# A change to a kernel

A Trainium2 kernel in raw Bass. Each change is traced through the code before it is run; then its result is given, and at the end why.

## The kernel

This version passes the check below.

~~~python
from contextlib import ExitStack
import concourse.bass as bass
from concourse import mybir
P = 128
NODES = 6
HEADS = 4
FIRST_ROWS = 40
SLOTS = 2
LN_EPS = BN_EPS = 1e-5
def build_rec_head(nc, ids, item_mm, cates, item_emb, cate_emb, mm_w, mm_b, ln_g, ln_b, gnn_W, gnn_a,
                   se_w1, se_b1, se_w2, se_b2, bi_W, mlp_w1, mlp_b1, bn1_g, bn1_b, mlp_w2, mlp_b2,
                   bn2_g, bn2_b, mlp_w3, mlp_b3, out):
    fp32, int32 = mybir.dt.float32, mybir.dt.int32
    ALU, ACT, AX = mybir.AluOpType, mybir.ActivationFunctionType, mybir.AxisListType
    B, L = ids.shape[0], ids.shape[1] - 1
    ZERO_ROW = item_emb.shape[0] - 1
    D = item_emb.shape[1]
    CATES = cate_emb.shape[0]
    HD = D // HEADS
    TILES = B // P
    PAIRS = NODES * (NODES - 1) // 2
    KC = NODES + PAIRS
    H1, H2 = mlp_w1.shape[1], mlp_w2.shape[1]
    SE = se_w1.shape[1]
    REAL = NODES - 1
    SC = 2 * HEADS
    LAST = TILES // SLOTS - 1
    PAIR0 = [sum(NODES - 1 - a for a in range(i)) for i in range(NODES)]
    ctx = ExitStack()
    with ctx:
        def sb(name, shape, dt=fp32):
            return ctx.enter_context(nc.sbuf_tensor(name, shape, dt))
        def ps(name, width):
            return ctx.enter_context(nc.psum_tensor(name, [P, width], fp32))
        def sem(name):
            return ctx.enter_context(nc.semaphore(name))
        ident = sb("ident", [P, P])
        cate_no_i = sb("cate_no_i", [CATES, 1], int32)
        cate_no = sb("cate_no", [CATES, 1])
        cate_sb = sb("cate_sb", [CATES, D])
        mmw_sb = sb("mmw_sb", [P, D])
        mmb_bc = sb("mmb_bc", [P, D])
        lng_bc = sb("lng_bc", [P, D])
        lnb_bc = sb("lnb_bc", [P, D])
        gnn_sb = sb("gnn_sb", [P, HEADS, HD])
        a_bc = sb("a_bc", [P, HEADS, 2, HD])
        score_w = sb("score_w", [P, 2, HEADS])
        se1_raw = sb("se1_raw", [P, NODES, SE])
        se2_raw = sb("se2_raw", [P, SE, NODES])
        se1_w = sb("se1_w", [P, SE, NODES + 1])
        se2_w = sb("se2_w", [P, NODES, SE + 1])
        bi_sb = sb("bi_sb", [P, REAL, D])
        w1_sb = sb("w1_sb", [P, KC, H1])
        w2_sb = sb("w2_sb", [P, H1 // P, H2])
        bn1g_bc = sb("bn1g_bc", [P, H1])
        bias1_bc = sb("bias1_bc", [P, H1])
        bn2g_bc = sb("bn2g_bc", [P, H2])
        bias2_bc = sb("bias2_bc", [P, H2])
        w3_bc = sb("w3_bc", [P, H2])
        b3_bc = sb("b3_bc", [P, 1])
        ids_raw = sb("ids_raw", [P, SLOTS, L + 1], int32)
        ids_use = sb("ids_use", [P, SLOTS, L + 1], int32)
        is_pad = sb("is_pad", [P, SLOTS, L])
        count = sb("count", [P, SLOTS, 1])
        inv_count = sb("inv_count", [P, SLOTS, 1])
        mm_sb = sb("mm_sb", [P, SLOTS, D])
        cates_sb = sb("cates_sb", [CATES, SLOTS, 2, P], int32)
        rows = sb("rows", [P, SLOTS, L + 1, D])
        onehot = sb("onehot", [CATES, 2, P])
        mmT = sb("mmT", [P, P])
        ln_stats = sb("ln_stats", [P, 6])
        ln_mv = sb("ln_mv", [P, 2])
        ln_eps = sb("ln_eps", [P, 1])
        ln_std = sb("ln_std", [P, 1])
        ln_rstd = sb("ln_rstd", [P, 1])
        img_pre = sb("img_pre", [P, D])
        hist_sum = sb("hist_sum", [P, D])
        mix = sb("mix", [P, SLOTS, NODES, NODES, D])
        xT = sb("xT", [P, REAL, P])
        scores = sb("scores", [P, NODES, SC])
        e = sb("e", [P, NODES, NODES, HEADS])
        att = sb("att", [P, NODES, NODES, HEADS])
        e_max = sb("e_max", [P, NODES, HEADS])
        att_sum = sb("att_sum", [P, NODES, HEADS])
        elu_e = sb("elu_e", [P, NODES, D])
        g = sb("g", [P, NODES, D])
        z = sb("z", [P, 1, NODES + 1])
        wa = sb("wa", [P, 2, HEADS, HD])
        se_p1 = sb("se_p1", [P, SE, NODES + 1])
        se_h = sb("se_h", [P, 1, SE + 1])
        se_p2 = sb("se_p2", [P, NODES, SE + 1])
        se_a = sb("se_a", [P, NODES])
        se_e = sb("se_e", [P, NODES])
        se_d = sb("se_d", [P, NODES])
        s = sb("s", [P, NODES, D])
        gT = sb("gT", [P, NODES, P])
        sT = sb("sT", [P, NODES, P])
        pairT = sb("pairT", [P, PAIRS, P])
        h1 = sb("h1", [P, H1])
        h1T = sb("h1T", [P, H1 // P, P])
        h2w = sb("h2w", [P, H2])
        logits = sb("logits", [P, TILES])
        probs = sb("probs", [P, TILES])
        outT = sb("outT", [TILES, P])
        ps_x = ps("ps_x", 512)
        ps_cate = ps("ps_cate", 512)
        ps_h1 = ps("ps_h1", H1)
        ps_hp = ps("ps_hp", 1024)
        ps_gs = ps("ps_gs", 1536)
        ps_y = ps_x[:, D:2 * D]
        ATT = NODES * NODES * HEADS
        leaky = ps_cate[:, 0:ATT].rearrange("p (n m h) -> p n m h", n=NODES, m=NODES)
        att_inv = ps_cate[:, ATT:ATT + NODES * HEADS].rearrange("p (n h) -> p n h", n=NODES)
        gate = ps_cate[:, 2 * ATT:2 * ATT + NODES]
        v = ps_gs[:, 0:NODES * D].rearrange("p (n d) -> p n d", n=NODES)
        ps_h2 = ps_gs[:, 1024:1024 + H2]
        ps_sc = ps_hp[:, REAL * D:REAL * D + REAL * SC]
        ids_loaded = [sem(f"ids_loaded{j}") for j in range(SLOTS)]
        mm_loaded = [sem(f"mm_loaded{j}") for j in range(SLOTS)]
        cates_loaded = [sem(f"cates_loaded{j}") for j in range(SLOTS)]
        id_row_landed = [sem(f"id_row_landed{j}") for j in range(SLOTS)]
        rows_a_landed = [sem(f"rows_a_landed{j}") for j in range(SLOTS)]
        rows_b_landed = [sem(f"rows_b_landed{j}") for j in range(SLOTS)]
        gathers_begun = sem("gathers_begun")
        loads_begun = sem("loads_begun")
        small_loaded = sem("small_loaded")
        w1_loaded = sem("w1_loaded")
        out_stored = sem("out_stored")
        zeros_made = sem("zeros_made")
        ident_made = sem("ident_made")
        cate_no_made = sem("cate_no_made")
        prep_step = sem("prep_step")
        weights_ready = sem("weights_ready")
        pad_known = sem("pad_known")
        pad_counted = sem("pad_counted")
        count_ready = sem("count_ready")
        ids_ready = sem("ids_ready")
        onehot_ready = sem("onehot_ready")
        mmT_ready = sem("mmT_ready")
        mmT_copied = sem("mmT_copied")
        y_ready = sem("y_ready")
        stats_ready = sem("stats_ready")
        meanvar_ready = sem("meanvar_ready")
        std_ready = sem("std_ready")
        rstd_ready = sem("rstd_ready")
        centred = sem("centred")
        img_pre_ready = sem("img_pre_ready")
        img_ready = sem("img_ready")
        cate_rows_ready = sem("cate_rows_ready")
        cate_rows_copied = sem("cate_rows_copied")
        idimgT_ready = sem("idimgT_ready")
        idimgT_copied = sem("idimgT_copied")
        rows_a_summed = sem("rows_a_summed")
        rows_summed = sem("rows_summed")
        hist_ready = sem("hist_ready")
        histT_ready = sem("histT_ready")
        histT_copied = sem("histT_copied")
        hp_ready = sem("hp_ready")
        scores_copied = sem("scores_copied")
        e_summed = sem("e_summed")
        e_leaky = sem("e_leaky")
        e_max_ready = sem("e_max_ready")
        e_shifted = sem("e_shifted")
        att_exp_ready = sem("att_exp_ready")
        att_summed = sem("att_summed")
        att_inv_ready = sem("att_inv_ready")
        att_ready = sem("att_ready")
        mixed = sem("mixed")
        v_ready = sem("v_ready")
        negpart_ready = sem("negpart_ready")
        elu_exp_ready = sem("elu_exp_ready")
        g_ready = sem("g_ready")
        z_ready = sem("z_ready")
        se_p1_ready = sem("se_p1_ready")
        se_h_ready = sem("se_h_ready")
        se_p2_ready = sem("se_p2_ready")
        se_a_ready = sem("se_a_ready")
        se_e_ready = sem("se_e_ready")
        se_d_ready = sem("se_d_ready")
        gate_ready = sem("gate_ready")
        s_ready = sem("s_ready")
        gT_ready = sem("gT_ready")
        gT_copied = sem("gT_copied")
        sT_ready = sem("sT_ready")
        sT_copied = sem("sT_copied")
        bilinear_ready = sem("bilinear_ready")
        pairs_ready = [sem(f"pairs_ready{i}") for i in range(REAL)]
        h1_pre_ready = sem("h1_pre_ready")
        h1_ready = sem("h1_ready")
        h1T_ready = sem("h1T_ready")
        h1T_copied = sem("h1T_copied")
        h2_pre_ready = sem("h2_pre_ready")
        h2_ready = sem("h2_ready")
        h2_weighted = sem("h2_weighted")
        logits_ready = sem("logits_ready")
        probs_ready = sem("probs_ready")
        probsT_ready = sem("probsT_ready")
        outT_ready = sem("outT_ready")
        def value(eng, x):
            return x if isinstance(x, int) else eng.snap(x)
        def over_tiles(eng, tile):
            for j in range(SLOTS):
                tile(0, j, j == 0, False)
            with eng.Fori(1, LAST) as i:
                for j in range(SLOTS):
                    tile(i, j, False, False)
            for j in range(SLOTS):
                tile(LAST, j, False, True)
        def preceding(i, j):
            return (i, j - 1) if j else (i - 1, SLOTS - 1)
        def following(i, j):
            return (i, j + 1) if j + 1 < SLOTS else (i + 1, 0)
        small_loads = [
            (cate_sb[:], cate_emb),
            (mmw_sb[:], mm_w),
            (mmb_bc[:], mm_b.partition_broadcast(P)),
            (lng_bc[:], ln_g.partition_broadcast(P)),
            (lnb_bc[:], ln_b.partition_broadcast(P)),
            (gnn_sb[:], gnn_W.rearrange("h i o -> i h o")),
            (a_bc[:].rearrange("p h t o -> p (h t o)"),
             gnn_a.rearrange("h t one -> (h t one)").partition_broadcast(P)),
            (se1_raw[:].rearrange("p n k -> p (n k)"), se_w1.rearrange("n k -> (n k)").partition_broadcast(P)),
            (se2_raw[:].rearrange("p k n -> p (k n)"), se_w2.rearrange("k n -> (k n)").partition_broadcast(P)),
            (z[:, 0, 0:SE], se_b1.partition_broadcast(P)),
            (se_a[:], se_b2.partition_broadcast(P)),
            (bi_sb[:], bi_W.rearrange("n d e -> d n e")),
            (w2_sb[:], mlp_w2.rearrange("(k p) n -> p k n", p=P)),
            (bn1g_bc[:], bn1_g.partition_broadcast(P)),
            (bias1_bc[:], mlp_b1.partition_broadcast(P)),
            (h1[:], bn1_b.partition_broadcast(P)),
            (bn2g_bc[:], bn2_g.partition_broadcast(P)),
            (bias2_bc[:], mlp_b2.partition_broadcast(P)),
            (h2w[:], bn2_b.partition_broadcast(P)),
            (w3_bc[:], mlp_w3.rearrange("k one -> (k one)").partition_broadcast(P)),
            (b3_bc[:], mlp_b3.partition_broadcast(P)),
        ]
        block = ctx.enter_context(nc.Block())
        @block.sync
        def _(sp):
            def load_ids(row, j):
                sp.dma_start(ids_raw[:, j, :], ids[bass.ds(row, P), :]).then_inc(ids_loaded[j], 16)
            def load_mm(row, j):
                sp.dma_start(mm_sb[:, j, :], item_mm[bass.ds(row, P), :]).then_inc(mm_loaded[j], 16)
            def load_cates(row, j):
                sp.dma_start(cates_sb[:, j, :, :],
                             cates[:, bass.ds(row, P)].partition_broadcast(CATES)).then_inc(cates_loaded[j], 16)
            for j in range(SLOTS):
                load_ids(j * P, j)
            for j in range(SLOTS):
                load_mm(j * P, j)
                load_cates(j * P, j)
            with sp.Fori(0, LAST) as i:
                for j in range(SLOTS):
                    n = value(sp, SLOTS * i + j + 1)
                    row = value(sp, (SLOTS * (i + 1) + j) * P)
                    sp.wait_ge(ids_ready, n)
                    sp.sem_inc(loads_begun, 1)
                    load_ids(row, j)
                    sp.wait_ge(mmT_ready, n)
                    sp.sem_inc(loads_begun, 1)
                    load_mm(row, j)
                    sp.wait_ge(onehot_ready, n)
                    sp.sem_inc(loads_begun, 1)
                    load_cates(row, j)
            sp.wait_ge(outT_ready, 1)
            sp.dma_start(out.rearrange("(t p) -> t p", p=P), outT[:]).then_inc(out_stored, 16)
            sp.wait_ge(out_stored, 16)
        @block.gpsimd
        def _(pool):
            nc.gpsimd.memset(ident[:], 0.0).then_inc(zeros_made, 1)
            pool.wait_ge(zeros_made, 1)
            nc.gpsimd.affine_select(out=ident[:], in_=ident[:], compare_op=ALU.not_equal, fill=1.0, base=0,
                                    pattern=[[-1, P]], channel_multiplier=1).then_inc(ident_made, 1)
            nc.gpsimd.iota(cate_no_i[:], pattern=[[0, 1]], base=0, channel_multiplier=1).then_inc(cate_no_made, 1)
            def gather(dst, j, column):
                return nc.gpsimd.indirect_dma_start(
                    out=dst, out_offset=None, in_=item_emb,
                    in_offset=bass.IndirectOffsetOnAxis(ap=ids_use[:, j, column:column + 1], axis=0))
            def tile(i, j, first, last):
                pool.wait_ge(ids_ready, value(pool, SLOTS * i + j + 1))
                pool.sem_inc(gathers_begun, 1)
                gather(mix[:, j, 3, 0, :], j, 0).then_inc(id_row_landed[j], 16)
                for k in range(FIRST_ROWS):
                    gather(rows[:, j, k, :], j, 1 + k).then_inc(rows_a_landed[j], 16)
                for k in range(FIRST_ROWS, L):
                    gather(rows[:, j, k, :], j, 1 + k).then_inc(rows_b_landed[j], 16)
            over_tiles(pool, tile)
        @block.scalar
        def _(act):
            for dst, src in small_loads:
                act.dma_start(dst, src).then_inc(small_loaded, 16)
            act.dma_start(w1_sb[:], mlp_w1.rearrange("(k p) n -> p k n", p=P)).then_inc(w1_loaded, 16)
            act.wait_ge(weights_ready, 1)
            def early(i, j):
                n = value(act, SLOTS * i + j + 1)
                act.wait_ge(mmT_ready, n)
                nc.scalar.copy(mmT[:], ps_x[:, 0:P]).then_inc(mmT_copied, 1)
                act.wait_ge(cate_rows_ready, n)
                nc.scalar.copy(mix[:, j, 1:3, 0, :], ps_cate[:, 0:2 * D].rearrange("p (n d) -> p n d", n=2))
                nc.scalar.copy(xT[:, 0:2, :], ps_cate[:, 2 * D:4 * D].rearrange("p (n d) -> p n d", n=2)
                               ).then_inc(cate_rows_copied, 1)
                act.wait_ge(meanvar_ready, n)
                nc.scalar.activation(ln_std[:], ln_mv[:, 1:2], ACT.Sqrt, bias=ln_eps[:, 0:1]).then_inc(std_ready, 1)
                act.wait_ge(img_pre_ready, n)
                nc.scalar.activation(mix[:, j, 4, 0, :], img_pre[:], ACT.Gelu).then_inc(img_ready, 1)
                act.wait_ge(idimgT_ready, n)
                nc.scalar.copy(xT[:, 2:4, :], ps_x[:, 2 * P:4 * P].rearrange("p (n s) -> p n s", n=2)
                               ).then_inc(idimgT_copied, 1)
            def copy_h1T(i, j):
                n = value(act, SLOTS * i + j + 1)
                act.wait_ge(h1T_ready, n)
                nc.scalar.copy(h1T[:].rearrange("p k s -> p (k s)"), ps_gs[:, 0:H1]).then_inc(h1T_copied, 1)
            def second_layer(i, j):
                act.wait_ge(h2_pre_ready, value(act, SLOTS * i + j + 1))
                nc.scalar.activation(ps_h2, ps_h2, ACT.Gelu).then_inc(h2_ready, 1)
            def tile(i, j, first, last):
                n = value(act, SLOTS * i + j + 1)
                act.wait_ge(histT_ready, n)
                nc.scalar.copy(xT[:, 4, :], ps_x[:, 0:P]).then_inc(histT_copied, 1)
                if not first:
                    copy_h1T(*preceding(i, j))
                act.wait_ge(e_shifted, n)
                nc.scalar.activation(att[:], leaky, ACT.Exp).then_inc(att_exp_ready, 1)
                if not first:
                    second_layer(*preceding(i, j))
                act.wait_ge(v_ready, n)
                nc.scalar.activation(elu_e[:], v, ACT.Relu, scale=-1.0).then_inc(negpart_ready, 1)
                act.wait_ge(negpart_ready, n)
                nc.scalar.activation(elu_e[:], elu_e[:], ACT.Exp, scale=-1.0).then_inc(elu_exp_ready, 1)
                act.wait_ge(gT_ready, n)
                nc.scalar.copy(gT[:].rearrange("p n s -> p (n s)"), ps_gs[:, 0:NODES * P]).then_inc(gT_copied, 1)
                act.wait_ge(se_a_ready, n)
                nc.scalar.activation(se_e[:], se_a[:], ACT.Exp, scale=-1.0).then_inc(se_e_ready, 1)
                if not last or j + 1 < SLOTS:
                    early(*following(i, j))
                act.wait_ge(h1_pre_ready, n)
                nc.scalar.activation(h1[:], ps_h1[:], ACT.Gelu).then_inc(h1_ready, 1)
            early(0, 0)
            over_tiles(act, tile)
            copy_h1T(LAST, SLOTS - 1)
            second_layer(LAST, SLOTS - 1)
            act.wait_ge(logits_ready, TILES)
            nc.scalar.activation(probs[:], logits[:], ACT.Sigmoid, bias=b3_bc[:, 0:1]).then_inc(probs_ready, 1)
            act.wait_ge(probsT_ready, 1)
            nc.scalar.copy(outT[:], ps_x[0:TILES, 0:P]).then_inc(outT_ready, 1)
        @block.vector
        def _(dve):
            def make_ids(n, count_loaded, j):
                dve.wait_ge(ids_loaded[j], count_loaded)
                nc.vector.tensor_scalar(is_pad[:, j, :], ids_raw[:, j, 1:L + 1], 0.0, None, ALU.is_equal
                                        ).then_inc(pad_known, 1)
                nc.vector.tensor_copy(ids_use[:, j, 0:1], ids_raw[:, j, 0:1])
                dve.wait_ge(pad_known, n)
                nc.vector.tensor_reduce(count[:, j, :], is_pad[:, j, :], AX.X, ALU.add, negate=True
                                        ).then_inc(pad_counted, 1)
                nc.vector.scalar_tensor_tensor(ids_use[:, j, 1:L + 1], is_pad[:, j, :], float(ZERO_ROW),
                                               ids_raw[:, j, 1:L + 1], ALU.mult, ALU.add)
                dve.wait_ge(pad_counted, n)
                nc.vector.tensor_scalar(count[:, j, :], count[:, j, :], float(L), 1.0, ALU.add, ALU.max
                                        ).then_inc(count_ready, 1)
                dve.wait_ge(count_ready, n)
                nc.vector.reciprocal(inv_count[:, j, :], count[:, j, :]).then_inc(ids_ready, 1)
            for j in range(SLOTS):
                make_ids(j + 1, 16, j)
            nc.vector.memset(mix[:, :, 0, 0, :], 0.0)
            nc.vector.memset(scores[:, 0, :], 0.0)
            nc.vector.memset(se_h[:], 1.0)
            nc.vector.memset(ln_eps[:], LN_EPS)
            dve.wait_ge(cate_no_made, 1)
            nc.vector.tensor_copy(cate_no[:], cate_no_i[:])
            dve.wait_ge(small_loaded, 16 * len(small_loads))
            scale = float(1.0 / (1.0 + BN_EPS) ** 0.5)
            nc.vector.tensor_scalar(bn1g_bc[:], bn1g_bc[:], scale, None, ALU.mult)
            nc.vector.tensor_scalar(bn2g_bc[:], bn2g_bc[:], scale, None, ALU.mult)
            nc.vector.tensor_scalar(se1_w[:, :, 0:NODES], se1_raw[:].rearrange("p n k -> p k n"), 1.0 / D, None,
                                    ALU.mult)
            nc.vector.tensor_copy(se1_w[:, :, NODES], z[:, 0, 0:SE])
            nc.vector.tensor_copy(se2_w[:, :, 0:SE], se2_raw[:].rearrange("p k n -> p n k"))
            nc.vector.tensor_copy(se2_w[:, :, SE], se_a[:])
            for t in range(2):
                nc.vector.tensor_tensor(wa[:, t, :, :], gnn_sb[:], a_bc[:, :, t, :], ALU.mult).then_inc(prep_step, 1)
            dve.wait_ge(prep_step, 2)
            nc.vector.memset(z[:], 1.0)
            for t in range(2):
                nc.vector.tensor_reduce(score_w[:, t, :], wa[:, t, :, :], AX.X, ALU.add)
            nc.vector.tensor_tensor(bias1_bc[:], bias1_bc[:], bn1g_bc[:], ALU.mult).then_inc(prep_step, 1)
            nc.vector.tensor_tensor(bias2_bc[:], bias2_bc[:], bn2g_bc[:], ALU.mult).then_inc(prep_step, 1)
            dve.wait_ge(prep_step, 4)
            nc.vector.tensor_tensor(bias1_bc[:], bias1_bc[:], h1[:], ALU.add)
            nc.vector.tensor_tensor(bias2_bc[:], bias2_bc[:], h2w[:], ALU.add)
            nc.vector.tensor_tensor(w2_sb[:], w2_sb[:], bn2g_bc[:].unsqueeze(1).to_broadcast([P, H1 // P, H2]),
                                    ALU.mult)
            dve.wait_ge(w1_loaded, 16)
            nc.vector.tensor_tensor(w1_sb[:], w1_sb[:], bn1g_bc[:].unsqueeze(1).to_broadcast([P, KC, H1]),
                                    ALU.mult).then_inc(weights_ready, 1)
            def early(i, j):
                n = value(dve, SLOTS * i + j + 1)
                loaded = value(dve, 16 * (i + 1))
                dve.wait_ge(y_ready, n)
                nc.vector.bn_stats(ln_stats[:], ps_y).then_inc(stats_ready, 1)
                dve.wait_ge(cates_loaded[j], loaded)
                dve.wait_ge(stats_ready, n)
                nc.vector.tensor_scalar(onehot[:], cates_sb[:, j, :, :], cate_no[:, 0:1], None, ALU.is_equal
                                        ).then_inc(onehot_ready, 1)
                nc.vector.bn_aggr(ln_mv[:], ln_stats[:]).then_inc(meanvar_ready, 1)
                dve.wait_ge(meanvar_ready, n)
                nc.vector.scalar_tensor_tensor(ps_y, ps_y, ln_mv[:, 0:1], lng_bc[:], ALU.subtract, ALU.mult
                                               ).then_inc(centred, 1)
                dve.wait_ge(std_ready, n)
                nc.vector.reciprocal(ln_rstd[:], ln_std[:]).then_inc(rstd_ready, 1)
                dve.wait_ge(centred, n)
                dve.wait_ge(rstd_ready, n)
                nc.vector.scalar_tensor_tensor(img_pre[:], ps_y, ln_rstd[:, 0:1], lnb_bc[:], ALU.mult, ALU.add
                                               ).then_inc(img_pre_ready, 1)
            def sum_first_rows(i, j):
                dve.wait_ge(rows_a_landed[j], value(dve, 16 * FIRST_ROWS * (i + 1)))
                nc.vector.tensor_reduce(rows[:, j, L, :], rows[:, j, 0:FIRST_ROWS, :].rearrange("p l d -> p d l"),
                                        AX.X, ALU.add).then_inc(rows_a_summed, 1)
            def score_last_layer(i, j):
                n = value(dve, SLOTS * i + j + 1)
                dve.wait_ge(h2_ready, n)
                nc.vector.tensor_tensor(h2w[:], ps_h2, w3_bc[:], ALU.mult).then_inc(h2_weighted, 1)
                dve.wait_ge(h2_weighted, n)
                t = value(dve, SLOTS * i + j)
                nc.vector.tensor_reduce(logits[:, bass.ds(t, 1)], h2w[:], AX.X, ALU.add).then_inc(logits_ready, 1)
            def tile(i, j, first, last):
                n = value(dve, SLOTS * i + j + 1)
                dve.wait_ge(rows_b_landed[j], value(dve, 16 * (L - FIRST_ROWS) * (i + 1)))
                dve.wait_ge(rows_a_summed, n)
                nc.vector.tensor_reduce(hist_sum[:], rows[:, j, FIRST_ROWS:L + 1, :].rearrange("p l d -> p d l"),
                                        AX.X, ALU.add).then_inc(rows_summed, 1)
                dve.wait_ge(rows_summed, n)
                nc.vector.tensor_scalar(mix[:, j, 5, 0, :], hist_sum[:], inv_count[:, j, 0:1], None, ALU.mult
                                        ).then_inc(hist_ready, 1)
                dve.wait_ge(hp_ready, n)
                nc.vector.tensor_copy(scores[:, 1:NODES, :], ps_sc.rearrange("p (n c) -> p n c", c=SC)
                                      ).then_inc(scores_copied, 1)
                dve.wait_ge(scores_copied, n)
                nc.vector.tensor_tensor(
                    e[:], scores[:, :, 0:HEADS].unsqueeze(2).to_broadcast([P, NODES, NODES, HEADS]),
                    scores[:, :, HEADS:SC].unsqueeze(1).to_broadcast([P, NODES, NODES, HEADS]), ALU.add
                ).then_inc(e_summed, 1)
                dve.wait_ge(e_summed, n)
                nc.vector.scalar_tensor_tensor(leaky, e[:], 0.2, e[:], ALU.mult, ALU.max).then_inc(e_leaky, 1)
                dve.wait_ge(e_leaky, n)
                nc.vector.tensor_reduce(e_max[:], leaky.rearrange("p n m h -> p n h m"), AX.X, ALU.max
                                        ).then_inc(e_max_ready, 1)
                dve.wait_ge(e_max_ready, n)
                nc.vector.tensor_tensor(leaky, leaky, e_max[:].unsqueeze(2).to_broadcast([P, NODES, NODES, HEADS]),
                                        ALU.subtract).then_inc(e_shifted, 1)
                dve.wait_ge(att_exp_ready, n)
                nc.vector.tensor_reduce(att_sum[:], att[:].rearrange("p n m h -> p n h m"), AX.X, ALU.add
                                        ).then_inc(att_summed, 1)
                dve.wait_ge(att_summed, n)
                nc.vector.reciprocal(att_inv, att_sum[:]).then_inc(att_inv_ready, 1)
                dve.wait_ge(att_inv_ready, n)
                nc.vector.tensor_tensor(att[:], att[:], att_inv.unsqueeze(2).to_broadcast([P, NODES, NODES, HEADS]),
                                        ALU.mult).then_inc(att_ready, 1)
                dve.wait_ge(att_ready, n)
                nc.vector.tensor_tensor(
                    mix[:, j, :, 1:NODES, :].rearrange("p n m (h o) -> p n (m h) o", h=HEADS),
                    att[:, :, 1:NODES, :].rearrange("p n m h -> p n (m h)").unsqueeze(3).to_broadcast(
                        [P, NODES, REAL * HEADS, HD]),
                    ps_hp[:, 0:REAL * D].rearrange("p (a o) -> p a o", o=HD).unsqueeze(1).to_broadcast(
                        [P, NODES, REAL * HEADS, HD]), ALU.mult).then_inc(mixed, 1)
                dve.wait_ge(mixed, n)
                nc.vector.tensor_reduce(v, mix[:, j, :, :, :].rearrange("p n m d -> p n d m"), AX.X, ALU.add
                                        ).then_inc(v_ready, 1)
                if not first:
                    score_last_layer(*preceding(i, j))
                if not last:
                    dve.wait_ge(v_ready, n)
                    make_ids(value(dve, SLOTS * (i + 1) + j + 1), value(dve, 16 * (i + 2)), j)
                dve.wait_ge(elu_exp_ready, n)
                nc.vector.scalar_tensor_tensor(g[:], elu_e[:], -1.0, v, ALU.add, ALU.max).then_inc(g_ready, 1)
                dve.wait_ge(g_ready, n)
                nc.vector.tensor_reduce(z[:, 0, 0:NODES], g[:], AX.X, ALU.add).then_inc(z_ready, 1)
                dve.wait_ge(z_ready, n)
                nc.vector.tensor_tensor(se_p1[:], z[:].to_broadcast([P, SE, NODES + 1]), se1_w[:], ALU.mult
                                        ).then_inc(se_p1_ready, 1)
                dve.wait_ge(se_p1_ready, n)
                nc.vector.tensor_reduce(se_h[:, 0, 0:SE], se_p1[:], AX.X, ALU.add).then_inc(se_h_ready, 1)
                dve.wait_ge(se_h_ready, n)
                nc.vector.scalar_tensor_tensor(se_p2[:], se_h[:].to_broadcast([P, NODES, SE + 1]), 0.0, se2_w[:],
                                               ALU.max, ALU.mult).then_inc(se_p2_ready, 1)
                dve.wait_ge(se_p2_ready, n)
                nc.vector.tensor_reduce(se_a[:], se_p2[:], AX.X, ALU.add).then_inc(se_a_ready, 1)
                dve.wait_ge(se_e_ready, n)
                nc.vector.tensor_scalar(se_d[:], se_e[:], 1.0, None, ALU.add).then_inc(se_d_ready, 1)
                dve.wait_ge(se_d_ready, n)
                nc.vector.reciprocal(gate, se_d[:]).then_inc(gate_ready, 1)
                dve.wait_ge(gate_ready, n)
                nc.vector.tensor_tensor(s[:], g[:], gate.unsqueeze(2).to_broadcast([P, NODES, D]), ALU.mult
                                        ).then_inc(s_ready, 1)
                dve.wait_ge(sT_ready, n)
                nc.vector.tensor_copy(sT[:].rearrange("p n s -> p (n s)"), ps_gs[:, NODES * P:2 * NODES * P]
                                      ).then_inc(sT_copied, 1)
                dve.wait_ge(bilinear_ready, n)
                dve.wait_ge(sT_copied, n)
                for a in range(REAL):
                    others = NODES - 1 - a
                    nc.vector.tensor_tensor(
                        pairT[:, PAIR0[a]:PAIR0[a] + others, :],
                        ps_hp[:, a * P:(a + 1) * P].unsqueeze(1).to_broadcast([P, others, P]),
                        sT[:, a + 1:NODES, :], ALU.mult).then_inc(pairs_ready[a], 1)
                if not last or j + 1 < SLOTS:
                    early(*following(i, j))
                    sum_first_rows(*following(i, j))
            early(0, 0)
            sum_first_rows(0, 0)
            over_tiles(dve, tile)
            score_last_layer(LAST, SLOTS - 1)
        @block.tensor
        def _(pe):
            pe.wait_ge(ident_made, 1)
            pe.wait_ge(weights_ready, 1)
            def project(m):
                nc.tensor.matmul(ps_hp[:, m * D:(m + 1) * D], xT[:, m, :],
                                 gnn_sb[:].rearrange("p h o -> p (h o)"), start=True, stop=True)
                return nc.tensor.matmul(ps_sc[:, m * SC:(m + 1) * SC], xT[:, m, :],
                                        score_w[:].rearrange("p t h -> p (t h)"), start=True, stop=True)
            def early_steps(i, j):
                n = value(pe, SLOTS * i + j + 1)
                loaded = value(pe, 16 * (i + 1))
                pe.wait_ge(mm_loaded[j], loaded)
                nc.tensor.transpose(ps_x[:, 0:P], mm_sb[:, j, :], ident[:]).then_inc(mmT_ready, 1)
                yield
                pe.wait_ge(mmT_copied, n)
                nc.tensor.matmul(ps_y, ident[:], mmb_bc[:], start=True, stop=False)
                nc.tensor.matmul(ps_y, mmT[:], mmw_sb[:], start=False, stop=True).then_inc(y_ready, 1)
                yield
                pe.wait_ge(onehot_ready, n)
                for k in range(2):
                    nc.tensor.matmul(ps_cate[:, k * D:(k + 1) * D], onehot[:, k, :], cate_sb[:], start=True, stop=True)
                nc.tensor.matmul(ps_cate[:, 2 * D:4 * D], cate_sb[:], onehot[:].rearrange("c k s -> c (k s)"),
                                 start=True, stop=True).then_inc(cate_rows_ready, 1)
                yield
                pe.wait_ge(id_row_landed[j], loaded)
                pe.wait_ge(img_ready, n)
                nc.tensor.transpose(ps_x[:, 2 * P:3 * P], mix[:, j, 3, 0, :], ident[:])
                nc.tensor.transpose(ps_x[:, 3 * P:4 * P], mix[:, j, 4, 0, :], ident[:]).then_inc(idimgT_ready, 1)
                yield
                pe.wait_ge(cate_rows_copied, n)
                pe.wait_ge(idimgT_copied, n)
                for m in range(REAL - 1):
                    project(m)
                yield
            def second_layer(i, j):
                n = value(pe, SLOTS * i + j + 1)
                pe.wait_ge(h1_ready, n)
                nc.tensor.matmul(ps_h2, ident[:], bias2_bc[:], start=True, stop=False)
                for k in range(H1 // P):
                    step = nc.tensor.transpose(ps_gs[:, k * P:(k + 1) * P], h1[:, k * P:(k + 1) * P], ident[:])
                step.then_inc(h1T_ready, 1)
                pe.wait_ge(h1T_copied, n)
                for k in range(H1 // P):
                    step = nc.tensor.matmul(ps_h2, h1T[:, k, :], w2_sb[:, k, :], start=False, stop=k == H1 // P - 1)
                step.then_inc(h2_pre_ready, 1)
            def tile(i, j, first, last):
                n = value(pe, SLOTS * i + j + 1)
                pe.wait_ge(hist_ready, n)
                nc.tensor.transpose(ps_x[:, 0:P], mix[:, j, 5, 0, :], ident[:]).then_inc(histT_ready, 1)
                pe.wait_ge(histT_copied, n)
                project(REAL - 1).then_inc(hp_ready, 1)
                if not first:
                    second_layer(*preceding(i, j))
                def layer1(lhsT, k, stop=False):
                    return nc.tensor.matmul(ps_h1[:], lhsT, w1_sb[:, k, :], start=False, stop=stop)
                nc.tensor.matmul(ps_h1[:], ident[:], bias1_bc[:], start=True, stop=False)
                pe.wait_ge(g_ready, n)
                for k in range(NODES):
                    step = nc.tensor.transpose(ps_gs[:, k * P:(k + 1) * P], g[:, k, :], ident[:])
                step.then_inc(gT_ready, 1)
                pe.wait_ge(gT_copied, n)
                for k in range(NODES // 2):
                    layer1(gT[:, k, :], k)
                pe.wait_ge(s_ready, n)
                for k in range(NODES):
                    step = nc.tensor.transpose(ps_gs[:, (NODES + k) * P:(NODES + k + 1) * P], s[:, k, :], ident[:])
                step.then_inc(sT_ready, 1)
                for k in range(NODES // 2, NODES):
                    layer1(gT[:, k, :], k)
                pe.wait_ge(sT_copied, n)
                for a in range(REAL):
                    step = nc.tensor.matmul(ps_hp[:, a * P:(a + 1) * P], bi_sb[:, a, :], sT[:, a, :],
                                            start=True, stop=True)
                step.then_inc(bilinear_ready, 1)
                ahead = early_steps(*following(i, j)) if not last or j + 1 < SLOTS else iter(())
                for a in range(REAL):
                    next(ahead, None)
                    pe.wait_ge(pairs_ready[a], n)
                    for k in range(PAIR0[a], PAIR0[a] + NODES - 1 - a):
                        step = layer1(pairT[:, k, :], NODES + k, stop=k == PAIRS - 1)
                step.then_inc(h1_pre_ready, 1)
            for _ in early_steps(0, 0):
                pass
            over_tiles(pe, tile)
            second_layer(LAST, SLOTS - 1)
            pe.wait_ge(probs_ready, 1)
            nc.tensor.transpose(ps_x[0:TILES, 0:P], probs[:], ident[:]).then_inc(probsT_ready, 1)
_PLAIN = ["item_emb", "cate_emb", "mm_w", "mm_b", "ln_g", "ln_b", "gnn_W", "gnn_a", "se_w1", "se_b1", "se_w2",
          "se_b2", "bi_W", "mlp_w1", "mlp_b1", "bn1_g", "bn1_b", "mlp_w2", "mlp_b2", "bn2_g", "bn2_b", "mlp_w3",
          "mlp_b3"]
def kernel(**inputs):
    import numpy as np
    import concourse.bacc as bacc
    from concourse.bass_utils import run_bass_kernel_spmd
    item_id = np.asarray(inputs["r_item_id"])
    arrays = {
        "ids": np.concatenate([item_id[:, None], np.asarray(inputs["r_item_seq"])], axis=1),
        "item_mm": np.ascontiguousarray(inputs["r_item_mm"]),
        "cates": np.stack([np.asarray(inputs["r_likes"]), np.asarray(inputs["r_views"])]),
    }
    for name in _PLAIN:
        arrays[name] = np.ascontiguousarray(inputs[f"L0_rec_{name}"])
    table = arrays["item_emb"]
    arrays["item_emb"] = np.concatenate([table, np.zeros((1, table.shape[1]), table.dtype)])
    nc = bacc.Bacc("TRN2", target_bir_lowering=False, num_devices=1)
    args = [nc.dram_tensor(f"in_{name}", a.shape, mybir.dt.from_np(a.dtype), kind="ExternalInput").ap()
            for name, a in arrays.items()]
    out = nc.dram_tensor("out_probs", (item_id.shape[0],), mybir.dt.float32, kind="ExternalOutput").ap()
    build_rec_head(nc, *args, out)
    r = run_bass_kernel_spmd(nc, [{f"in_{name}": a for name, a in arrays.items()}], core_ids=[0])
    return r.results[0]["out_probs"]
~~~

## The check

Each version is built for the chip and then run in the instruction-level simulator with its race detector on. The run must end, and the outputs must be finite and agree with the reference within bounds. A version can fail by a data race, a semaphore race, a deadlock, NaN or inf, wrong values, a read of memory that it has not written, or a refusal by the build. The simulator fills memory that was never written with NaN and refuses most reads of bytes that still belong to an earlier tile.

## Change 1, to the kernel above

~~~diff
--- before.py
+++ after.py
@@ -5,6 +5,7 @@
 NODES = 6
 HEADS = 4
 FIRST_ROWS = 40
+LATE_FROM = 2
 SLOTS = 2
 LN_EPS = BN_EPS = 1e-5
 def build_rec_head(nc, ids, item_mm, cates, item_emb, cate_emb, mm_w, mm_b, ln_g, ln_b, gnn_W, gnn_a,
@@ -71,6 +72,7 @@
         ln_stats = sb("ln_stats", [P, 6])
         ln_mv = sb("ln_mv", [P, 2])
         ln_eps = sb("ln_eps", [P, 1])
+        exp_warm = sb("exp_warm", [P, 1])
         ln_std = sb("ln_std", [P, 1])
         ln_rstd = sb("ln_rstd", [P, 1])
         img_pre = sb("img_pre", [P, D])
@@ -291,6 +293,8 @@
                 act.dma_start(dst, src).then_inc(small_loaded, 16)
             act.dma_start(w1_sb[:], mlp_w1.rearrange("(k p) n -> p k n", p=P)).then_inc(w1_loaded, 16)
             act.wait_ge(weights_ready, 1)
+            def bring_exp_table():
+                nc.scalar.activation(exp_warm[:], ln_eps[:], ACT.Exp)
             def early(i, j):
                 n = value(act, SLOTS * i + j + 1)
                 act.wait_ge(mmT_ready, n)
@@ -306,23 +310,24 @@
                 act.wait_ge(idimgT_ready, n)
                 nc.scalar.copy(xT[:, 2:4, :], ps_x[:, 2 * P:4 * P].rearrange("p (n s) -> p n s", n=2)
                                ).then_inc(idimgT_copied, 1)
-            def copy_h1T(i, j):
+                bring_exp_table()
+            def hidden_layers(i, j):
                 n = value(act, SLOTS * i + j + 1)
+                act.wait_ge(h1_pre_ready, n)
+                nc.scalar.activation(h1[:], ps_h1[:], ACT.Gelu).then_inc(h1_ready, 1)
                 act.wait_ge(h1T_ready, n)
-                nc.scalar.copy(h1T[:].rearrange("p k s -> p (k s)"), ps_gs[:, 0:H1]).then_inc(h1T_copied, 1)
-            def second_layer(i, j):
-                act.wait_ge(h2_pre_ready, value(act, SLOTS * i + j + 1))
+                nc.scalar.copy(h1T[:].rearrange("p k s -> p (k s)"), ps_h1[:]).then_inc(h1T_copied, 1)
+                act.wait_ge(h2_pre_ready, n)
                 nc.scalar.activation(ps_h2, ps_h2, ACT.Gelu).then_inc(h2_ready, 1)
             def tile(i, j, first, last):
                 n = value(act, SLOTS * i + j + 1)
                 act.wait_ge(histT_ready, n)
                 nc.scalar.copy(xT[:, 4, :], ps_x[:, 0:P]).then_inc(histT_copied, 1)
-                if not first:
-                    copy_h1T(*preceding(i, j))
                 act.wait_ge(e_shifted, n)
                 nc.scalar.activation(att[:], leaky, ACT.Exp).then_inc(att_exp_ready, 1)
                 if not first:
-                    second_layer(*preceding(i, j))
+                    hidden_layers(*preceding(i, j))
+                    bring_exp_table()
                 act.wait_ge(v_ready, n)
                 nc.scalar.activation(elu_e[:], v, ACT.Relu, scale=-1.0).then_inc(negpart_ready, 1)
                 act.wait_ge(negpart_ready, n)
@@ -333,12 +338,9 @@
                 nc.scalar.activation(se_e[:], se_a[:], ACT.Exp, scale=-1.0).then_inc(se_e_ready, 1)
                 if not last or j + 1 < SLOTS:
                     early(*following(i, j))
-                act.wait_ge(h1_pre_ready, n)
-                nc.scalar.activation(h1[:], ps_h1[:], ACT.Gelu).then_inc(h1_ready, 1)
             early(0, 0)
             over_tiles(act, tile)
-            copy_h1T(LAST, SLOTS - 1)
-            second_layer(LAST, SLOTS - 1)
+            hidden_layers(LAST, SLOTS - 1)
             act.wait_ge(logits_ready, TILES)
             nc.scalar.activation(probs[:], logits[:], ACT.Sigmoid, bias=b3_bc[:, 0:1]).then_inc(probs_ready, 1)
             act.wait_ge(probsT_ready, 1)
@@ -545,12 +547,21 @@
                 for m in range(REAL - 1):
                     project(m)
                 yield
+            def layer1(lhsT, k, stop=False):
+                return nc.tensor.matmul(ps_h1[:], lhsT, w1_sb[:, k, :], start=False, stop=stop)
+            def late_pairs(i, j):
+                n = value(pe, SLOTS * i + j + 1)
+                for a in range(LATE_FROM, REAL):
+                    pe.wait_ge(pairs_ready[a], n)
+                    for k in range(PAIR0[a], PAIR0[a + 1]):
+                        step = layer1(pairT[:, k, :], NODES + k, stop=k == PAIRS - 1)
+                step.then_inc(h1_pre_ready, 1)
             def second_layer(i, j):
                 n = value(pe, SLOTS * i + j + 1)
                 pe.wait_ge(h1_ready, n)
                 nc.tensor.matmul(ps_h2, ident[:], bias2_bc[:], start=True, stop=False)
                 for k in range(H1 // P):
-                    step = nc.tensor.transpose(ps_gs[:, k * P:(k + 1) * P], h1[:, k * P:(k + 1) * P], ident[:])
+                    step = nc.tensor.transpose(ps_h1[:, k * P:(k + 1) * P], h1[:, k * P:(k + 1) * P], ident[:])
                 step.then_inc(h1T_ready, 1)
                 pe.wait_ge(h1T_copied, n)
                 for k in range(H1 // P):
@@ -563,9 +574,8 @@
                 pe.wait_ge(histT_copied, n)
                 project(REAL - 1).then_inc(hp_ready, 1)
                 if not first:
+                    late_pairs(*preceding(i, j))
                     second_layer(*preceding(i, j))
-                def layer1(lhsT, k, stop=False):
-                    return nc.tensor.matmul(ps_h1[:], lhsT, w1_sb[:, k, :], start=False, stop=stop)
                 nc.tensor.matmul(ps_h1[:], ident[:], bias1_bc[:], start=True, stop=False)
                 pe.wait_ge(g_ready, n)
                 for k in range(NODES):
@@ -586,15 +596,18 @@
                                             start=True, stop=True)
                 step.then_inc(bilinear_ready, 1)
                 ahead = early_steps(*following(i, j)) if not last or j + 1 < SLOTS else iter(())
-                for a in range(REAL):
-                    next(ahead, None)
+                for a in range(LATE_FROM):
                     pe.wait_ge(pairs_ready[a], n)
-                    for k in range(PAIR0[a], PAIR0[a] + NODES - 1 - a):
-                        step = layer1(pairT[:, k, :], NODES + k, stop=k == PAIRS - 1)
-                step.then_inc(h1_pre_ready, 1)
+                    for k in range(PAIR0[a], PAIR0[a + 1]):
+                        layer1(pairT[:, k, :], NODES + k)
+                        if k % 2:
+                            next(ahead, None)
+                for _ in ahead:
+                    pass
             for _ in early_steps(0, 0):
                 pass
             over_tiles(pe, tile)
+            late_pairs(LAST, SLOTS - 1)
             second_layer(LAST, SLOTS - 1)
             pe.wait_ge(probs_ready, 1)
             nc.tensor.transpose(ps_x[0:TILES, 0:P], probs[:], ident[:]).then_inc(probsT_ready, 1)
~~~

### Trace

1. The hunks in order.
 - `LATE_FROM = 2`: a constant.
 - `exp_warm`: SBUF, 4 bytes per partition.
 - ACT `bring_exp_table`: Exp of `ln_eps` into `exp_warm`, no semaphore. It is called at the end of `early` and after `hidden_layers` in a non-first tile.
 - ACT `hidden_layers`: joins Gelu of `ps_h1`, the `h1T` copy (now out of `ps_h1`, not `ps_gs`) and Gelu of `ps_h2`. It runs one tile late, after `att_exp_ready`.
 - ACT tile end and epilogue: the old Gelu on `h1_pre_ready` leaves; the epilogue calls `hidden_layers(LAST, 1)`.
 - PE `layer1` is hoisted, and `late_pairs` takes groups a = 2..4 and increments `h1_pre_ready`. `second_layer` transposes `h1` into `ps_h1`.
 - PE tile: `late_pairs` is called before `second_layer`. Only groups 0 and 1 stay in place, with `next(ahead)` after odd k, then a drain of `ahead`.
 - PE epilogue: `late_pairs(LAST, 1)`.

2. Indices. `PAIR0` has 6 entries: 0, 5, 9, 12, 14, 15. `PAIR0[a + 1]` at a = 4 reads entry 5, which is 15. Early groups cover k = 0..8 and late groups k = 9..13, then 14, where `stop=k == PAIRS - 1` holds. All 15 pair terms are added once, in the old order. Odd k (1, 3, 5, 7) gives four `next` calls, and `for _ in ahead` runs the fifth step, so all five early steps execute.

3. `exp_warm` and `ln_eps`. The input is written by `nc.vector.memset(ln_eps[:], LN_EPS)`, ahead of `weights_ready` on the vector queue, and ACT waits for `weights_ready` before `early(0, 0)`. The old Sqrt bias read the same bytes under the same wait. exp(1e-5) is finite. Do two writes of `exp_warm` lie unordered? After the one in `early`, ACT issues the `histT_copied` increment; PE waits for it, increments `hp_ready`, DVE reaches `e_shifted`, and ACT waits for that before the next warm. After the warm behind `hidden_layers`, `negpart_ready` is raised by a later ACT instruction and waited for by ACT. The Trainium skill describes the ScalarE queue as strict FIFO, so both chains order the writes. Four extra bytes among large buffers is small growth; L and H2 are not printed, so no total can be formed.

4. Does the `ps_h1` accumulation survive being left open? Tile n does the bias with `start=True`, gT terms 0..5 and pairs 0..8. Between and after those pairs come early steps into `ps_x`, `ps_cate` and `ps_hp`, then tile n+1's hist transpose (`ps_x`) and `project` (`ps_hp`). None targets `ps_h1`. Widths 512, 512, H1, 1024 and 1536 occupy 1, 1, 1, 2 and 3 banks when H1 is 512, eight in all; a `start` clears only its own bank by the Trainium skill's PSUM page. The partial sum is intact when `late_pairs` adds k = 9..14.

5. Reuse of `ps_h1` for transposes. ACT reads `ps_h1` for Gelu and increments `h1_ready`; PE waits `pe.wait_ge(h1_ready, n)` before transposing. ACT then copies under `h1T_ready`, and PE waits `h1T_copied`. Only later does tile n+1's bias matmul restart `ps_h1`, so the copy has finished. The `ps_h2` group opens in the third bank of `ps_gs` (columns 1024 on) and the transposes now land elsewhere, so its bits remain. Copy shapes agree: `h1T` flattened is [P, H1].

6. The `ps_gs` bank uses. Column range 0:768 holds `v` (banks 0 and 1), 768:1536 holds sT. Can DVE writing `v` for tile n+1 collide with PE or ACT? PE and ACT work in `ps_h1` and in bank 2 at that time, so no shared bank. sT of tile n was read by DVE itself before, and PE waited `sT_copied` before touching `ps_h2`. The next gT transposes wait `g_ready`, which DVE issues after `score_last_layer`; sT waits `s_ready`, later still. The Gelu over `ps_h2` precedes that through `h2_ready`. No overlap appears.

7. Suspicion: step five of `ahead` writes `ps_hp` columns 0:512 and `ps_sc` at 640 on, while DVE may still read `ps_hp` for groups 2..4, and PE no longer waits `pairs_ready[2]` and `[3]` first. Step three waits `onehot_ready` n+1; step five waits `idimgT_copied` n+1, which follows `img_ready`, then `img_pre_ready`. DVE issues those in `early(*following(i, j))`, after all five pair products in its strict FIFO. Moreover the `centred` and `rstd_ready` waits lie between. So `project` is behind every pair read.

8. Are `pairT` and `sT` held long enough? Late matmuls of tile n read `pairT[9:15]` during tile n+1. DVE rewrites `pairT` only after `bilinear_ready` n+1, whose matmul PE issues after those; matmuls complete in program order. `sT` is read by the bilinear matmuls and the DVE products only; its next copy waits `sT_ready` n+1.
 `h1` is rewritten only under the next `h1_pre_ready`, after the transposes; `h1T` only under the next `h1T_ready`, after the `ps_h2` matmuls that ACT awaited by `h2_pre_ready`.

9. Deadlock, first trips. Tile 0: no late work; PE ends after early(1), which needs DVE `early(1)` and ACT `early(1)`. ACT reaches it from `se_a_ready` without any `h1_pre_ready` wait. PE gives mmT, y, cate, idimg in the order ACT and DVE ask.
 Tile 1: ACT copies hist, PE projects and raises `hp_ready`, then waits `pairs_ready[2..4]` ≥ 1, already given. It raises `h1_pre_ready` to 1. DVE raises `e_shifted` to 2, ACT gives `att_exp_ready`, then Gelu raises `h1_ready` to 1 and the exchange ends with `h2_ready` 1. DVE meanwhile reaches `v_ready` 2 without needing it, then waits `h2_ready` ≥ 1. ACT goes on to `v_ready`. No cycle.
 A middle trip repeats with n. At the end, PE `late_pairs(LAST, 1)` and `second_layer` match ACT `hidden_layers(LAST, 1)` and DVE `score_last_layer`, so `logits_ready` reaches TILES.

10. Semaphore order. For `pairs_ready[a]` ≥ n waited in tile n+1, increment n+1 needs `bilinear_ready` n+1, issued by PE after that wait. For `h1_pre_ready`, increment n+1 comes after PE passed `h1_ready` n, so after ACT's wait. `h1_ready`, `h1T_ready`, `h1T_copied` and `h2_pre_ready` alternate between the two queues in a single handshake. No wait can be met by a stray increment.

11. Among the removed waits: the Gelu at tile end on `h1_pre_ready` and the `h1T` copy on `h1T_ready` move with their work, and the in-place waits for groups 2..4 move to `late_pairs`. Step one's transpose into `ps_x[:, 0:P]` follows `histT_copied` of the same tile, waited by PE. `ps_cate` is rewritten in step three after `onehot_ready`, which follows DVE's read of `gate`; ACT's read of `leaky` ended at `att_exp_ready`. Snapped values grow by one per PE tile, fewer than DVE already takes.

12. Weighing. No fault stands. The riskiest new access is `project` writing `ps_hp` without the group waits, closed by `pe.wait_ge(onehot_ready, n)` and `pe.wait_ge(idimgT_copied, n)` behind DVE's ordered queue. Next is the transpose into `ps_h1`, closed by `h1_ready` and `h1T_copied`. The version is expected to pass.

Verdict before the run: it passes the check (chance of passing: 90 in 100).

### Result

The version passed the check.

## Why change 1 passed

A near version failed with a data race:

~~~text
PsumBankConflict: PSUM bank conflict (core 0): PE WRITE(ps_gs) and the earlier DVE WRITE(ps_gs) both use PSUM bank 5, partitions 0-31, and nothing orders them: the earlier instruction is DVE instruction #93 and engine PE is only synchronized with DVE instructions through #88.
Prior Instruction I-1478 : DVE TensorReduce wait:S[mixed]>=2 out=[dt.float32@ps_gs_set:[[1536, 128], [1, 768]]] in=[dt.float32@mix_set+4608:[[9216, 128], [768, 6], [1, 128], [128, 6]]] op=AluOpType.add axis=AxisListType.X  update:S[v_ready]++1
[cut]
~~~

From that version to this one:

~~~diff
--- before.py
+++ after.py
@@ -317,5 +317,5 @@
                 nc.scalar.activation(h1[:], ps_h1[:], ACT.Gelu).then_inc(h1_ready, 1)
                 act.wait_ge(h1T_ready, n)
-                nc.scalar.copy(h1T[:].rearrange("p k s -> p (k s)"), ps_gs[:, 0:H1]).then_inc(h1T_copied, 1)
+                nc.scalar.copy(h1T[:].rearrange("p k s -> p (k s)"), ps_h1[:]).then_inc(h1T_copied, 1)
                 act.wait_ge(h2_pre_ready, n)
                 nc.scalar.activation(ps_h2, ps_h2, ACT.Gelu).then_inc(h2_ready, 1)
@@ -562,5 +562,5 @@
                 nc.tensor.matmul(ps_h2, ident[:], bias2_bc[:], start=True, stop=False)
                 for k in range(H1 // P):
-                    step = nc.tensor.transpose(ps_gs[:, k * P:(k + 1) * P], h1[:, k * P:(k + 1) * P], ident[:])
+                    step = nc.tensor.transpose(ps_h1[:, k * P:(k + 1) * P], h1[:, k * P:(k + 1) * P], ident[:])
                 step.then_inc(h1T_ready, 1)
                 pe.wait_ge(h1T_copied, n)
~~~

The easiest place to break was the scratch space for the h1 transposes. The change moves `hidden_layers` behind the attention Exp. Once `att_exp_ready` is raised, DVE can run ahead to `v`, columns 0:768 of `ps_gs`, without waiting for the delayed layer.

The near version still transposed into `ps_gs[:, k * P:(k + 1) * P]`. Its message names the DVE reduce that waits `S[mixed]>=2` and writes `v`, against a PE write in bank 5. The PE instruction is cut off; it is likely one of those transposes. PE was synchronized only through DVE #88. Counting back from #93, that fits the `e_shifted` subtract, the last DVE step ACT awaits before Exp.

In the kernel before the change, `copy_h1T` preceded that Exp on ACT. The chain `h1T_ready`, copy, `att_exp_ready`, `mixed` therefore put `v` after the transposes and their copy.

This version removes the overlap: both the transposes and the copy use `ps_h1`. `pe.wait_ge(h1_ready, n)` protects Gelu's read, and `pe.wait_ge(h1T_copied, n)` precedes the bias matmul that reopens `ps_h1`. `ps_h2` begins at column 1024, in another bank from `v`.

The ordering rule comes from the message; the skill's PSUM page likewise forbids two engines in one bank and quadrant at once.

On a chip. No chip run of this version is shown, and a pass in the simulator leaves that open.

The trace in hindsight. Steps 5 and 6 decided it: the h1 transposes now stay in `ps_h1`, guarded by `h1_ready` and `h1T_copied`, while DVE writes `v` in the first two banks of `ps_gs`. Neither step says that the old copy-before-Exp order had protected `ps_gs`, and step 12 ranks the `project` write to `ps_hp` above this place. The recounts hold: `PAIR0` is 0, 5, 9, 12, 14, 15; k = 0..8 stay in place, k = 9..14 come late, and four odd k advance `ahead`. The bank total in step 4 is conditional on an H1 that is not printed. The pass settles the ordering and hand-off doubts of steps 7 to 10 for the simulator's run only.

To carry over. When work is delayed past a semaphore that releases another engine, check which PSUM banks its scratch shares with what that engine writes next, since the old issue position may have been the only ordering.
